# A change to a kernel

A Trainium2 kernel in raw Bass. Each change is traced through the code before it is run; then its result is given, and at the end why.

## The inputs

From the reference program:

~~~python
kernel_name = 'mk_early_fusion_d1_tok_img1024_r4_550f61'
~~~

The reference program's inputs, by name, type and shape:

~~~text
x: float32 [16, 3, 256, 256]
txt: float32 [16, 128, 256]
L0_tok_scharr: float32 [2, 1, 3, 3]
L0_attn_qkv_w: float32 [768, 256]
L0_attn_qkv_b: float32 [768]
L0_attn_proj_w: float32 [256, 256]
L0_attn_proj_b: float32 [256]
L0_ffn_gate_w: float32 [8, 256]
L0_ffn_gate_b: float32 [8]
L0_ffn_w1: float32 [8, 256, 352]
L0_ffn_b1: float32 [8, 352]
L0_ffn_w3: float32 [8, 256, 352]
L0_ffn_b3: float32 [8, 352]
L0_ffn_w2: float32 [8, 352, 256]
L0_ffn_b2: float32 [8, 256]
L0_ffn_sw1: float32 [256, 352]
L0_ffn_sb1: float32 [352]
L0_ffn_sw3: float32 [256, 352]
L0_ffn_sb3: float32 [352]
L0_ffn_sw2: float32 [352, 256]
L0_ffn_sb2: float32 [256]
~~~

## The kernel

This version passes the check below. Parts that the changes do not touch are left out, as marked.

~~~python
from contextlib import ExitStack
import concourse.bass as bass
from concourse import mybir
F32 = mybir.dt.float32
F16 = mybir.dt.float16
U32 = mybir.dt.uint32
I32 = mybir.dt.int32
ALU = mybir.AluOpType
ACT = mybir.ActivationFunctionType
AX = mybir.AxisListType.X
P = 128
IMG = 256
C = 256
KC = C // P
HEADS, HD = 16, 16
QUADS, G = 4, 4
WINDOW = 64
SCALE = HD ** -0.5
# ... lines 19 to 30 left out
BLK = 8
# ... lines 32 to 37 left out
def need(eng, sem, value):
    if not (isinstance(value, int) and value <= 0):
        eng.wait_ge(sem, value)
def program(nc, x, txt, scharr, qkv_w, qkv_b, proj_w, proj_b, gate_w, gate_b, w1, b1, w3, b3, w2, b2,
            sw1, sb1, sw3, sb3, sw2, sb2, k_ident, k_sel, k_own_dx, k_mask_a, k_mask_t, k_aug_k, k_turn_c,
            k_parity, k_before, k_tri, k_ebase, k_tile, out):
# ... lines 44 to 47 left out
    N = T * P
# ... lines 49 to 56 left out
    with ExitStack() as ctx:
# ... lines 58 to 60 left out
        before = sb("before", [P, E, E])
# ... lines 62 to 79 left out
        tile_i = sb("tile_i", [P, E], I32)
        tile_f = sb("tile_f", [P, E])
        back = sb("back", [P, E])
        tile_cum = sb("tile_cum", [1, E])
        tile_red = sb("tile_red", [1, 4, NT])
        tile_tab = sb("tile_tab", [1, 2, NT], I32)
        w1_h = sb("w1_h", [P, EA, KC, HID], F16)
        w1_l = sb("w1_l", [P, EA, KC, HID], F16)
        w3_h = sb("w3_h", [P, EA, KC, HID], F16)
        w3_l = sb("w3_l", [P, EA, KC, HID], F16)
        w2_h = sb("w2_h", [P, EA, HC, C], F16)
        w2_l = sb("w2_l", [P, EA, HC, C], F16)
        with ExitStack() as pa:
            def sa(name, shape, dt=F32):
                return pa.enter_context(nc.sbuf_tensor(name, shape, dt))
            stage = sa("stage", [P, 2 * NW + HC * C])
            nat = stage[:, 0:8 * C].rearrange("p (j c) -> p j c", c=C)
# ... lines 97 to 103 stand in the diff
            taps = sa("taps", [P, 6])
            conv_h = sa("conv_h", [P, 2, 32], F16)
            conv_l = sa("conv_l", [P, 2, 32], F16)
            strip = sa("strip", [P, 2, BLK, IMG], F16)
            bq4 = sa("bq4", [P, 6])
            bv = sa("bv", [P, C])
            pb = sa("pb", [P, C])
            gb = sa("gb", [P, E])
            qkvT_h = sa("qkvT_h", [P, KC, 3 * C], F16)
            qkvT_l = sa("qkvT_l", [P, KC, 3 * C], F16)
            projT_h = sa("projT_h", [P, KC, C], F16)
            projT_l = sa("projT_l", [P, KC, C], F16)
            gateT_h = sa("gateT_h", [P, KC, E], F16)
            gateT_l = sa("gateT_l", [P, KC, E], F16)
            xin = sa("xin", [P, 2, 3, IMG])
            gray = xin[:, :, 0]
            gray_hl = sa("gray_hl", [P, 2, 2, IMG + 2], F16)
# ... lines 121 to 131 left out
            q_n = sa("q_n", [P, 2, N], F16)
            q_h = sa("q_h", [P, 2, 2, N], F16)
            q_l = sa("q_l", [P, 2, N], F16)
            k_h = sa("k_h", [P, 2, N], F16)
            k_l = sa("k_l", [P, 2, N], F16)
            v_pad = sa("v_pad", [P, T, HEADS, 2 * HD])
# ... lines 138 to 142 left out
            mx = sa("mx", [P, 2, T, P], F16)
            k_a = sa("k_a", [P, QUADS, N], F16)
            aug_r = sa("aug_r", [P, N], F16)
            prob = sa("prob", [P, 2, G, N])
# ... lines 147 to 181 left out
            moved = se("moved", [P, E, B * T, 2])
            b2b = se("b2b", [P, E, C])
            xg = se("xg", [P, 2, 2, C])
            xe_h = se("xe_h", [P, 2, KC, TW], F16)
            xe_l = se("xe_l", [P, 2, KC, TW], F16)
            yo = se("yo", [P, 2, 2, C])
            x2c = se("x2c", [P, 2, 2, KC, N], F16)
            h1c = se("h1c", [P, 2, T, C])
            yg = se("yg", [P, 2, T, 2, C])
            idxc = se("idxc", [P, 2, T, 2], U32)
            acc = se("acc", [P, 2, T, C])
            u3 = se("u3", [P, 2, N])
            prd = se("prd", [P, 2, N])
            hs = se("hs", [P, 2, N])
            hT_h = se("hT_h", [P, 2, HC, N], F16)
            hT_l = se("hT_l", [P, 2, HC, N], F16)
        s = {n: ctx.enter_context(nc.semaphore(n)) for n in (
# ... lines 199 to 205 stand in the diff
            "total", "padidx", "padsc", "tab", "tabc",
            "xg0", "xg1", "xT3", "xeh", "xel", "up", "u3", "prod", "silu", "hl", "yps", "yo", "st0", "st1",
            "cx0", "cx1", "ch0", "ch1", "idxc", "g0", "g1", "cup", "cu3", "cprod", "csilu", "chl", "cyps", "gated", "bgated",
            "cacc", "cfirst", "cdone", "co0", "co1")}
        N_CONST, N_CONST2 = 5, 8
        def mm3(out_ap, lh, ll, rh, rl, start, stop):
            nc.tensor.matmul(out_ap, lh, rh, start=start, stop=False)
            nc.tensor.matmul(out_ap, lh, rl, start=False, stop=False)
            return nc.tensor.matmul(out_ap, ll, rh, start=False, stop=stop)
        def row(v):
            return v.rearrange("(a n) -> a n", a=1)
        def rows_of(c):
            return P if c < HC - 1 else HLAST
        def bank_tiles(k):
            return ps[:, FB + k, :].rearrange("p (t d) -> p t d", t=2) if k == 0 else ps[:, FB + 1:FB + 2, 0:C]
        def own_half(v):
            return bass.AP(tensor=v.tensor, offset=v.offset, ap=[v.ap[0], v.ap[1], [4 * HD, HEADS // 2], [3 * HD, 2], [1, HD]])
# ... lines 223 to 246 left out
        def _(sp):
# ... lines 248 to 259 left out
            def strips(n):
                sp.wait_ge(s["gray_st"], 64 + 32 * n + 32)
                for a in range(2):
                    for dx in range(3):
                        line = gray_d[a, 0:DXR, dx:dx + IMG]
                        src = bass.AP(tensor=line.tensor, offset=line.offset, ap=[line.ap[0], [32 * (IMG + 2), BLK], [1, IMG]])
                        sp.dma_start(strip[DXR * dx:DXR * (dx + 1), a], src).then_inc(s["strip"], 16)
            load_x(0)
            sp.dma_start(filt[:, :, :].rearrange("p j n -> p (j n)"), scharr.rearrange("a b c d -> b (a c d)").to_broadcast([P, 18])).then_inc(s["consts_f"], 16)
            for dst, src in ((sel, k_sel), (own_dx, k_own_dx)):
                sp.dma_start(dst[:], src).then_inc(s["consts_f"], 16)
            sp.wait_ge(s["gray_z"], 1)
            for a in range(2):
                sp.dma_start(gray_d[a, 0:1, :], gray_hl[0:1, a, 0, :]).then_inc(s["gray_st"], 16)
                sp.dma_start(gray_d[a, IMG + 1:IMG + 4, :], gray_hl[0:3, a, 0, :]).then_inc(s["gray_st"], 16)
            sp.dma_start(nat[:, 0:6, :], qkv_w.rearrange("(j p) c -> p j c", p=P)).then_inc(s["nat_in"], 16)
            sp.dma_start(ident[:], k_ident).then_inc(s["nat_in"], 16)
            sp.dma_start(nat[:, 6:8, :], proj_w.rearrange("(j p) c -> p j c", p=P)).then_inc(s["nat_in"], 16)
            sp.dma_start(gate_n[:, :], gate_w).then_inc(s["nat_in"], 16)
            sp.dma_start(rows_qb[:, :], qkv_b.rearrange("(j p) -> j p", p=P)).then_inc(s["nat_in"], 16)
            sp.wait_ge(s["pads"], 2)
            for dst, be, bs in ((rows_b1, b1, sb1), (rows_b3, b3, sb3)):
                f = dst[:, :, :].rearrange("e c p -> e (c p)")
                sp.dma_start(f[0:E, 0:HID], be).then_inc(s["rb_in"], 16)
                sp.dma_start(f[E:EA, 0:HID], row(bs)).then_inc(s["rb_in"], 16)
            gray_out(0)
            load_x(1)
            load_txt(0)
# ... lines 288 to 294 stand in the diff
            for dst, src in ((before, k_before), (tri, k_tri), (ebase, k_ebase), (tile_no, k_tile)):
                sp.dma_start(dst[:], src).then_inc(s["consts2"], 16)
            sp.wait_ge(s["strip"], 96)
            gray_out(1)
            sp.wait_ge(s["conv"], 2)
            strips(1)
            def store(n):
                need(sp, s["h1s"], n + 1)
                sp.dma_start(h1_d[n], h1[:, :, :]).then_inc(s["h1_out"], 16)
                need(sp, s["x2l"], n + 1)
                sp.dma_start(x2_d[n], x2[:, :, :, :]).then_inc(s["x2_out"], 16)
            def swap(n, ch):
                sp.wait_ge(s["sum"], 4 * n + 2 * ch + 2)
                need(sp, s["lnd"], 2 * n + ch)
                need(sp, s["aof"], 2 * n + ch)
                for g in range(G):
                    lo, hi = slice(32 * g, 32 * g + HD), slice(32 * g + HD, 32 * g + 2 * HD)
# ... lines 312 to 322 stand in the diff
                    gray_out(i + 2)
# ... lines 324 to 331 stand in the diff
            def rows(dram, r):
                return dram[bass.ds(r, TW), :].rearrange("(t p) d -> p t d", p=P)
            sp.wait_ge(s["total"], 1)
            sp.wait_ge(s["scat"], 96 * B)
            sp.wait_ge(s["x2_out"], 16 * B)
            sp.wait_ge(s["h1_out"], 16 * B)
            sp.wait_ge(s["padidx"], 1)
            for e in range(E):
                behind = sp.value_load(pad_row[0:1, e:e + 1], min_val=0, max_val=E * REGION - TW)
                sp.dma_start(rows(xs_d, behind), zrow[:, :].rearrange("p (a c) -> p a c", a=1).to_broadcast([P, 2, C])).then_inc(s["padsc"], 16)
            sp.wait_ge(s["padsc"], 16 * E)
            sp.wait_ge(s["tab"], 1)
            def load_tile(j, par, used):
                need(sp, s["xT3"], used)
                first = sp.value_load(tile_tab[0:1, 1, bass.ds(j, 1)], min_val=0, max_val=E * REGION - TW)
                sp.dma_start(xg[:, par], rows(xs_d, first)).then_inc(s[f"xg{par}"], 16)
# ... lines 348 to 375 left out
        def _(pe):
# ... lines 377 to 403 left out
            def turn_rows(src, sem):
                for k in range(KC):
                    for t in range(T):
                        last = nc.tensor.transpose(ps[:, FB + k, t * P:(t + 1) * P], src[:, t, k * P:(k + 1) * P], ident[:, :])
                last.then_inc(sem, 1)
            def qk(n, c):
                for k in range(KC):
                    w = slice(c * P, (c + 1) * P)
                    last = mm3(ps[:, FB + (c < 2), 0:N], qkvT_h[:, k, w], qkvT_l[:, k, w], xT_h[:, k, :], xT_l[:, k, :],
                               k == 0, k == KC - 1)
                last.then_inc(s["qk"], 1)
            def by_rows(lh, ll, rh, rl, sem, tiles=range(T)):
                for t in tiles:
                    for k in range(KC):
                        r = slice(t * P, (t + 1) * P)
# ... lines 419 to 422 left out
            def smax(n, q):
                c, pr = q // 2, q % 2
                for at, g in enumerate(ORDER):
                    need(pe, s["exp"], 16 * n + 4 * q - 3 + at)
# ... lines 427 to 430 left out
                for t in range(T):
                    for f in range(2):
                        n0 = t * P + HALF * f
                        lo = max(0, n0 - WINDOW)
                        for g in ORDER:
                            r = slice(32 * g, 32 * g + 32)
                            last = nc.tensor.matmul(ps[HALF * f:HALF * (f + 1), g, (t + 1) * P - (n0 + HALF - lo):(t + 1) * P], q_h[r, pr, c, n0:n0 + HALF],
                                                    k_h[r, c, lo:n0 + HALF], start=False, stop=True, skip_group_check=True)
                last.then_inc(s["smax"], 1)
            def masks(heads):
                for g in heads:
                    nc.tensor.matmul(ps[:, g, 0:N], ident_h[:, :], mask_t[:, :].rearrange("p (a w) -> p a w", a=1).to_broadcast([P, T, P]),
                                     start=True, stop=False, skip_group_check=True)
            def masks_and_turn(n, q):
                pe.wait_ge(s["mx"], 8 * n + 2 * q + 1)
                masks((2, 3))
                pe.wait_ge(s["mx"], 8 * n + 2 * q + 2)
                masks((0, 1))
                for t in range(T):
                    last = nc.tensor.matmul(ps[:, t, N:512], mx[:, q % 2, t, :], ident_h[:, :], start=False, stop=True, skip_group_check=True)
                last.then_inc(s["mxT"], 1)
# ... lines 452 to 458 stand in the diff
                            m0 = j * P + HALF * f
                            w = min(P, N - m0)
                            km, qn = slice(m0, m0 + HALF), slice(m0, m0 + w)
                            for g in ORDER:
                                r = slice(32 * g, 32 * g + 32)
                                kk, qq = ((k_h[r, c, km], q_h[r, pr, c, qn]), (k_l[r, c, km], q_h[r, pr, c, qn]), (k_a[r, q, km], aug_r[r, qn]))[step]
                                last = nc.tensor.matmul(ps[HALF * f:HALF * (f + 1), g, j * P:j * P + w], kk, qq, start=False, stop=step == 2,
                                                        skip_group_check=True)
                last.then_inc(s["st"], 1)
            def attend(n, q):
                need(pe, s["sum"], 4 * n + q)
                pe.wait_ge(s["exp"], 16 * n + 4 * q + G)
                for j in range(T):
                    for f in range(2):
                        m0 = j * P + HALF * f
                        w = min(P, N - m0)
                        for g in range(G):
# ... lines 476 to 478 left out
                last.then_inc(s["av"], 1)
            def gate(n):
                for t in range(T):
                    for k in range(KC):
                        r = slice(t * P, (t + 1) * P)
# ... lines 484 to 495 left out
                last.then_inc(s["pos"], 1)
            def front_x(n):
                pe.wait_ge(s["xn1"], n + 1)
                turn_rows(xn1, s["xT"])
            def value(tiles):
                by_rows(xT_h, xT_l, qkvT_h[:, :, 2 * C:], qkvT_l[:, :, 2 * C:], s["vps"], tiles)
            def tail_logits(n):
                pe.wait_ge(s["x2l"], n + 1)
                gate(n)
            conv(0, 0)
            conv(0, 1)
            pe.wait_ge(s["edge"], 2)
            front_x(0)
            pe.wait_ge(s["xTl"], 1)
            qk(0, 2)
            qk(0, 0)
            pe.wait_ge(s["k_lo"], 1)
# ... lines 513 to 519 stand in the diff
                smax(i, 0)
                if back1:
                    attend(i - 1, 3)
                pe.wait_ge(s["k_lo"], 2 * i + 2)
                pe.wait_ge(s["q_lo"], 2 * i + 2)
                value(range(2))
                masks_and_turn(i, 0)
                value(range(2, T))
                scores(i, 0)
                pe.wait_ge(s["vaug"], 2 * i + 2)
                if back2:
                    position(i - 2)
                if not last:
                    conv(i + 1, 0)
                smax(i, 1)
                attend(i, 0)
                if back2:
                    pe.wait_ge(s["pp"], i - 1)
                if not last:
                    conv(i + 1, 1)
                masks_and_turn(i, 1)
                scores(i, 1)
                if not last:
                    pe.wait_ge(s["edge"], 2 * i + 4)
# ... lines 544 to 550 stand in the diff
                    pe.wait_ge(s["h1"], 2 * i)
                if not last:
                    front_x(i + 1)
                masks_and_turn(i, 2)
                scores(i, 2)
                if not last:
                    pe.wait_ge(s["xTl"], i + 2)
                    qk(i + 1, 2)
                    qk(i + 1, 0)
                smax(i, 3)
                attend(i, 2)
                if not last:
                    pe.wait_ge(s["k_lo"], 2 * i + 3)
                    pe.wait_ge(s["q_lo"], 2 * i + 3)
                if back1:
                    pe.wait_ge(s["xn2"], i)
                    turn_rows(xn2[:, 1 - par], s["xT2"])
                masks_and_turn(i, 3)
                scores(i, 3)
                if back1:
                    tail_logits(i - 1)
                if not last:
                    qk(i + 1, 3)
                if back1:
# ... lines 575 to 581 stand in the diff
            pe.wait_ge(s["pp"], B - 1)
            pe.wait_ge(s["aol"], 2 * B)
            by_rows(aoT_h, aoT_l, projT_h, projT_l, s["pj"])
            pe.wait_ge(s["h1"], 2 * B)
            pe.wait_ge(s["xn2"], B)
            turn_rows(xn2[:, (B - 1) % 2], s["xT2"])
            tail_logits(B - 1)
            pe.wait_ge(s["lgs"], B)
            position(B - 1)
            pe.wait_ge(s["pp"], B)
            nc.tensor.matmul(ps[:, 0, 0:E], tri[:, 1, :], counts[:, :], start=True, stop=True).then_inc(s["total"], 1)
            pe.wait_ge(s["tab"], 1)
            pe.wait_ge(s["w_lo"], 4 * EA)
            def turn_tile(n, par, nth):
                pe.wait_ge(s[f"xg{par}"], nth)
                need(pe, s["xel"], n - 1)
                for t in range(2):
# ... lines 599 to 611 left out
            def down(n, par, t, e, names):
                for c in range(HC):
                    m = rows_of(c)
                    r = slice(t * P, (t + 1) * P)
# ... lines 616 to 663 left out
        def _(act):
# ... lines 665 to 674 left out
            for j in range(8):
                for k in range(KC):
                    at = j * KC + k
                    dst = qkvT_h[:, k, j * P:(j + 1) * P] if j < 6 else projT_h[:, k, (j - 6) * P:(j - 5) * P]
                    nc.scalar.mul(dst, ps[:, at // 4, P * (at % 4):P * (at % 4 + 1)], SCALE if j < 2 else 1.0)
# ... lines 680 to 685 left out
            def root(n, k):
# ... lines 687 to 689 left out
                nc.scalar.activation(lnv[:, k, :], mv[:, k, :, 1], ACT.Ln, bias=eps[:, :]).then_inc(s["lnv" + tag], 1)
                act.wait_ge(s["lnv" + tag], n + 1)
                nc.scalar.activation(rstd[:, k, :], lnv[:, k, :], ACT.Exp, scale=-0.5).then_inc(s["rst" + tag], 1)
            def norm_rows(n, k, src, dst, done):
                act.wait_ge(s["nmr" + str(k + 1)], n + 1)
                for t in range(T):
                    last = nc.scalar.activation(dst[:, t, :], src[:, t, :], ACT.Identity, scale=nwt[:, k, t:t + 1], bias=nmr[:, k, t:t + 1])
                last.then_inc(done, 1)
            def norm1_rows(n):
                need(act, s["xT"], n)
                norm_rows(n, 0, h, xn1, s["xn1"])
            def norm2_rows(n, par):
                need(act, s["scat"], 96 * n - 96)
                norm_rows(n, 1, h1, xn2[:, par], s["xn2"])
            def xt_high(n):
                act.wait_ge(s["xT"], n + 1)
                need(act, s["vps"], n)
# ... lines 707 to 726 stand in the diff
                for g in ORDER:
                    nc.scalar.activation(prob[:, q % 2, g, :], ps[:, g, 0:N], ACT.Exp).then_inc(s["exp"], 1)
            def low_part(n, q):
                act.wait_ge(s["av"], 4 * n + q + 1)
                need(act, s["swap"], 256 * (2 * n + q // 2))
                nc.scalar.copy(sums[:, q % 2, :], ps[:, 4, 0:N]).then_inc(s["low"], 1)
            def row_sums(n, ch):
                act.wait_ge(s["swap"], 256 * (2 * n + ch + 1))
                need(act, s["aof"], 2 * n + ch)
                nc.scalar.activation(rd[:, :], den[:, :], ACT.Ln).then_inc(s["lnd"], 1)
                act.wait_ge(s["lnd"], 2 * n + ch + 1)
                nc.scalar.activation(rd[:, :], rd[:, :], ACT.Exp, scale=-1.0).then_inc(s["rd"], 1)
            def ao_high(n, ch):
                act.wait_ge(s["aof"], 2 * n + ch + 1)
                need(act, s["pj"], n)
                nc.scalar.copy(aoT_h[:, ch, :], aof[:, :]).then_inc(s["aoh"], 1)
            def x2_high(n):
                act.wait_ge(s["xT2"], n + 1)
                need(act, s["x2_out"], 16 * n)
                nc.scalar.copy(x2[:, 0], ps[:, FB:FB + 2, 0:N]).then_inc(s["x2h"], 1)
            def gate_exp(n):
                act.wait_ge(s["lgs"], n + 1)
                nc.scalar.activation(rex[:, :, :], lgs[:, :, :], ACT.Exp).then_inc(s["rexp"], 1)
            gray_high(1)
            root(0, 0)
            norm1_rows(0)
            xt_high(0)
# ... lines 754 to 766 stand in the diff
                low_part(i, 0)
                if back1:
                    row_sums(i - 1, 1)
                if back1:
                    ao_high(i - 1, 1)
                softmax_exp(i, 1)
                if not last:
                    root(i + 1, 0)
                if after_next(i):
                    gray_high(i + 2)
                if not last:
                    norm1_rows(i + 1)
                low_part(i, 1)
                if not last:
                    xt_high(i + 1)
                softmax_exp(i, 2)
                if back1:
                    root(i - 1, 1)
                if not last:
                    k_out(i + 1, 0)
                if back1:
# ... lines 788 to 797 stand in the diff
                softmax_exp(i, 3)
                ao_high(i, 0)
                if back1:
                    gate_exp(i - 1)
            images(act, body)
            low_part(B - 1, 3)
            row_sums(B - 1, 1)
            ao_high(B - 1, 1)
            root(B - 1, 1)
            norm2_rows(B - 1, 1)
            x2_high(B - 1)
            gate_exp(B - 1)
            act.wait_ge(s["tab"], 1)
            def up_bias(n, par, c, e, width, nm):
                m = rows_of(c)
                o = (par + c) % 2
# ... lines 814 to 856 left out
        def _(dve):
# ... lines 858 to 866 left out
            nc.vector.scalar_tensor_tensor(gray, gray, GRAY_R, xin[:, :, 1], ALU.mult, ALU.add).then_inc(s["gsum0"], 1)
            dve.wait_ge(s["gsum0"], 1)
            nc.vector.scalar_tensor_tensor(gray, xin[:, :, 2], GRAY_B, gray, ALU.mult, ALU.add).then_inc(s["gray"], 1)
# ... lines 870 to 876 left out
            link(nc.vector.tensor_reduce(taps[:, :], tap_f[:, :, :], AX, ALU.add))
            link(nc.vector.tensor_scalar(taps[:, :], taps[:, :], 0.5 * GRAY_W[1], None, ALU.mult))
            for q in range(2):
                link(nc.vector.tensor_scalar(conv_f[:, q, :], sel[:, 0, :], taps[:, 3 * q:3 * q + 1], None, ALU.mult))
                for dy in (1, 2):
                    link(nc.vector.scalar_tensor_tensor(conv_f[:, q, :], sel[:, dy, :], taps[:, 3 * q + dy:3 * q + dy + 1], conv_f[:, q, :], ALU.mult, ALU.add))
# ... lines 883 to 887 left out
            for j in range(8):
                for k in range(KC):
                    at = j * KC + k
                    w = slice(j * P, (j + 1) * P) if j < 6 else slice((j - 6) * P, (j - 5) * P)
# ... lines 892 to 897 left out
            def edge_sum(n, f):
# ... lines 899 to 901 left out
                nc.vector.tensor_reduce(h[:, f, :], ps[:, FB + f, :].rearrange("p (q w) -> p w q", q=2), AX, ALU.add, apply_absolute_value=True
                                        ).then_inc(s["edge"], 1)
            def norm_stats(n, k, src):
                tag = str(k + 1)
                need(dve, s["var" + tag], n)
                for t in range(T):
                    ins = nc.vector.bn_stats(stats[:, k, t, :], src[:, t, :])
# ... lines 909 to 914 left out
            def norm_scale(n, k):
# ... lines 916 to 920 left out
                nc.vector.scalar_tensor_tensor(nwt[:, k, :], mv[:, k, :, 1], eps[:, 0:1], nwt[:, k, :], ALU.add, ALU.mult).then_inc(s["nwt" + tag], 1)
                dve.wait_ge(s["nwt" + tag], 3 * n + 2)
                nc.vector.tensor_scalar(nwt[:, k, :], nwt[:, k, :], -0.5, 1.5, ALU.mult, ALU.add).then_inc(s["nwt" + tag], 1)
# ... lines 924 to 934 left out
            def v_out(n):
                dve.wait_ge(s["vps"], n + 1)
                need(dve, s["av"], 4 * n)
                for k, (t0, t1) in enumerate(((0, 2), (2, T))):
                    nc.vector.tensor_tensor(own_half(v_pad[:, t0:t1]), bank_tiles(k).rearrange("p t (a r d) -> p t a r d", a=HEADS // 2, r=2),
                                            bv[:, :].rearrange("p (b a r d) -> p b a r d", b=1, a=HEADS // 2, r=2).to_broadcast(
                                                [P, t1 - t0, HEADS // 2, 2, HD]),
                                            ALU.add).then_inc(s["vaug"], 1)
            def q_low(n, c):
                dve.wait_ge(s["q_ev"], 2 * n + c + 1)
                nc.vector.scalar_tensor_tensor(q_l[:, c, :], ps[:, FB + 1, 0:N], bq4[:, c:c + 1], q_n[:, c, :],
                                               ALU.add, ALU.subtract).then_inc(s["q_lo"], 1)
            def k_low(n, c):
                dve.wait_ge(s["k_hi"], 2 * n + c + 1)
                need(dve, s["st"], 4 * n + 2 * c - 2)
                nc.vector.scalar_tensor_tensor(k_l[:, c, :], ps[:, FB, 0:N], bq4[:, 2 + c:3 + c], k_h[:, c, :],
                                               ALU.add, ALU.subtract).then_inc(s["k_lo"], 1)
            def row_max(n, q):
                need(dve, s["mxT"], 4 * n + q - 1)
                pr = q % 2
                col = HD * (1 - pr)
                dve.wait_ge(s["smax"], 4 * n + q + 1)
                for g in (2, 0):
                    nc.vector.tensor_reduce(mx[:, pr].rearrange("p t (g r) -> p g t r", g=G)[:, g:g + 2, :, col],
                                            ps[:, g:g + 2, 0:N].rearrange("p g (t w) -> p g t w", t=T), AX, ALU.max).then_inc(s["mx"], 1)
            def augment(n, q):
                dve.wait_ge(s["mxT"], 4 * n + q + 1)
                dve.wait_ge(s["q_lo"], 2 * n + q // 2 + 1)
                need(dve, s["st"], 4 * n + q)
                nc.vector.scalar_tensor_tensor(aug_r[:, :].rearrange("p (t w) -> p t w", t=T), q_l[:, q // 2, :].rearrange("p (t w) -> p t w", t=T),
                                               parity[:, q % 2:q % 2 + 1], ps[:, 0:T, N:512], ALU.mult, ALU.subtract).then_inc(s["aug"], 1)
            def total(n, q):
                dve.wait_ge(s["low"], 4 * n + q + 1)
                nc.vector.tensor_tensor(sums[:, q % 2, HALF:N], ps[:, 5, HALF:N], sums[:, q % 2, HALF:N], ALU.add).then_inc(s["sum"], 1)
# ... lines 969 to 972 left out
            def residual(n, par):
# ... lines 974 to 976 left out
                for k, (t0, t1) in enumerate(((0, 2), (2, T))):
                    nc.vector.tensor_tensor(h1[:, t0:t1, :], bank_tiles(k), hp[:, par, t0:t1, :], ALU.add).then_inc(s["h1"], 1)
# ... lines 979 to 1000 left out
            def route_scores(n):
                then = routing(n, 1)
                dve.wait_ge(s["rexp"], n + 1)
                then(nc.vector.tensor_reduce(rsum[:, :], rex[:, :, :], AX, ALU.add))
                then(nc.vector.reciprocal(rinv[:, :], rsum[:, :]))
                then(nc.vector.tensor_tensor(score[:, :, :], rex[:, :, :], per_tile(rinv[:, :], E), ALU.mult))
                then(nc.vector.tensor_tensor(biased[:, :, :], score[:, :, :], gb[:, :].rearrange("p (a e) -> p a e", a=1).to_broadcast([P, T, E]), ALU.add))
                for t in range(T):
                    bi = biased[:, t, :]
                    other = bi.rearrange("p (a e) -> p a e", a=1).to_broadcast([P, E, E])
                    own = bi.rearrange("p (e a) -> p e a", a=1).to_broadcast([P, E, E])
                    nc.vector.tensor_tensor(cmp1[:, t], other, own, ALU.is_gt)
                    ins = nc.vector.tensor_tensor(cmp2[:, t], other, own, ALU.is_equal)
                then(ins)
            def route_choice(n):
# ... lines 1016 to 1018 left out
                then(nc.vector.tensor_tensor(cmp1[:, :, :, :], cmp1[:, :, :, :], cmp2[:, :, :, :], ALU.add))
                then(nc.vector.tensor_reduce(rank[:, :, :], cmp1[:, :, :, :], AX, ALU.add))
# ... lines 1021 to 1025 left out
                then(nc.vector.tensor_reduce(wts[:, bass.ds(n * T, T), :] if not isinstance(n, int) else wts[:, n * T:(n + 1) * T, :],
                                             pickw[:, :, :, :], AX, ALU.add))
# ... lines 1028 to 1035 left out
            def slots(n):
                then = placing(n, 0)
                dve.wait_ge(s["pos"], n + 1)
                then(nc.vector.tensor_tensor(slot[:, :, :], ps[:, FB + 1, N:N + T * E].rearrange("p (t e) -> p t e", t=T),
                                             ebase[:, :].rearrange("p (a e) -> p a e", a=1).to_broadcast([P, T, E]), ALU.add))
                nc.vector.tensor_tensor(pickw[:, :, 0, :], pick[:, :, 0, :], slot[:, :, :], ALU.mult)
                nc.vector.tensor_tensor(pickw[:, :, 1, :], pick[:, :, 1, :], slot[:, :, :], ALU.mult)
                then(nc.vector.tensor_reduce(chosen_n[:, :], chosen[:, :, :].rearrange("p t e -> p e t"), AX, ALU.add))
                nc.vector.tensor_tensor(counts[:, :], counts[:, :], chosen_n[:, :], ALU.add).then_inc(s["pp"], 1)
            def places(n):
                then = placing(n, 2)
                then(nc.vector.tensor_reduce(slot_f[:, :, :], pickw[:, :, :, :], AX, ALU.add))
# ... lines 1048 to 1051 left out
            dve.wait_ge(s["vz"], 1)
# ... lines 1053 to 1058 left out
            dve.wait_ge(s["consts"], 16 * N_CONST)
# ... lines 1060 to 1125 left out
            nc.vector.tensor_tensor(pad_row[:, :], ps[0:1, 0, 0:E], ebase[0:1, :], ALU.add).then_inc(s["padidx"], 1)
            shift_by = TW.bit_length() - 1
            link(nc.vector.tensor_scalar(tile_i[:, :], tot, float(TW - 1), None, ALU.add))
# ... lines 1129 to 1131 left out
            for e in range(1, E):
                link(nc.vector.tensor_tensor(tile_cum[:, e:e + 1], tile_cum[:, e - 1:e], tile_f[0:1, e:e + 1], ALU.add))
# ... lines 1134 to 1138 left out
            link(nc.vector.tensor_reduce(tile_red[:, 0, :], tile_cmp[:, :, :], AX, ALU.add))
            link(nc.vector.tensor_reduce(tile_red[:, 1, :], tile_mul[:, :, :], AX, ALU.add))
# ... lines 1141 to 1146 left out
            link(nc.vector.tensor_tensor(tile_red[:, 3, :], tile_red[:, 3, :], tile_red[:, 1, :], ALU.add))
# ... lines 1148 to 1150 left out
            link(nc.vector.tensor_scalar(back[:, :], tile_f[:, :], float(TW), float(-REGION), ALU.mult, ALU.add))
# ... lines 1152 to 1154 left out
            link(nc.vector.tensor_reduce(place[:, :, :], moved[:, :, :, :].rearrange("p e n k -> p n k e"), AX, ALU.add))
            link(nc.vector.tensor_copy(dest[:, :, :], place[:, :, :]))
            def times(n, par, c, e, width, nm):
# ... lines 1158 to 1163 left out
                nc.vector.scalar_tensor_tensor(prd[0:m, o, 0:width], ps[0:m, 2 * o + 1, 0:width], bias, u3[0:m, o, 0:width],
                                               ALU.add, ALU.mult).then_inc(s[nm + "prod"], 1)
# ... lines 1166 to 1175 left out
            def tile_out(n, par, t, e):
                dve.wait_ge(s["yps"], 2 * n + t + 1)
                if t == 0 and not (isinstance(n, int) and n < 2):
                    dve.wait_ge(s[f"st{par}"], in_slot(n - 2, par))
                nc.vector.tensor_tensor(yo[:, par, t, :], ps[:, 4 + t, 0:C], b2b[:, bass.ds(e, 1), :].rearrange("p a n -> p (a n)"),
                                        ALU.add).then_inc(s["yo"], 1)
# ... lines 1182 to 1217 left out
            def body_c(n, par, last):
                for t in range(T):
# ... lines 1220 to 1226 left out
                    nc.vector.tensor_tensor(acc[:, par, t, :], ps[:, 4 + t, 0:C], h1c[:, par, t, :], ALU.add).then_inc(s["cacc"], 1)
                    if not last:
                        hidden_low(n + 1, 1 - par, t, N, "c")
                dve.wait_ge(s[f"g{par}"], 6 * in_slot(n, par))
                dve.wait_ge(s["cacc"], 3 * n + 3)
                for k in range(2):
                    for t in range(T):
                        w = wts[:, bass.ds(n * T + t, 1), k] if not isinstance(n, int) else wts[:, n * T + t:n * T + t + 1, k]
                        ins = nc.vector.scalar_tensor_tensor(acc[:, par, t, :], yg[:, par, t, k, :], w, acc[:, par, t, :], ALU.mult, ALU.add)
                    if k == 0:
                        ins.then_inc(s["cfirst"], 1)
                        dve.wait_ge(s["cfirst"], n + 1)
                ins.then_inc(s["cdone"], 1)
                if not (isinstance(n, int) and n + 2 >= B):
                    fetch_idx(n + 2, par)
            groups(dve, B, body_c)
        @block.gpsimd
        def _(pool):
            gates = []
            def gate():
# ... lines 1247 to 1252 stand in the diff
                gate()
                nc.gpsimd.tensor_scalar(gray, gray, GRAY_R, None, ALU.mult)
                nc.gpsimd.tensor_scalar(xin[:, :, 2], xin[:, :, 2], GRAY_B, None, ALU.mult).then_inc(s["gsum"], 1)
                pool.wait_ge(s["gsum"], 2 * n - 1)
# ... lines 1257 to 1266 stand in the diff
                need(pool, s["h1"], 2 * n - 2)
                nc.gpsimd.tensor_tensor(hp[:, par], h[:, :, :], pb[:, :].rearrange("p (a c) -> p a c", a=1).to_broadcast([P, T, C]),
                                        ALU.add).then_inc(s["hp"], 1)
            def shared_bias(n):
                pool.wait_ge(s["xn2"], n + 1)
                nc.gpsimd.tensor_tensor(h1[:, :, :], h1[:, :, :], sb2b[:, :].rearrange("p (a c) -> p a c", a=1).to_broadcast([P, T, C]),
                                        ALU.add).then_inc(s["h1s"], 1)
            def ao_low(n, ch):
                pool.wait_ge(s["aoh"], 2 * n + ch + 1)
                need(pool, s["pj"], n)
                nc.gpsimd.tensor_tensor(aoT_l[:, ch, :], aof[:, :], aoT_h[:, ch, :], ALU.subtract).then_inc(s["aol"], 1)
            def gray_low(n):
                pool.wait_ge(s["gray_hi"], n + 1)
                nc.gpsimd.tensor_tensor(gray_hl[:, 1, :, 1:IMG + 1], gray, gray_hl[:, 0, :, 1:IMG + 1], ALU.subtract).then_inc(s["gray_lo"], 1)
            def scatter(n, par):
                pool.wait_ge(s["idx"], (PP_ + 1) * (n + 1))
# ... lines 1283 to 1287 left out
            def weights_in(e):
                a1, a3, a2 = (sw1, sw3, sw2) if e == E else (w1[e], w3[e], w2[e])
                d = stage
                for dst, hi, src in ((d[:, 0:NW].rearrange("p (k n) -> p k n", k=KC), w1_h[:, e], a1.rearrange("(k p) n -> p k n", p=P)),
                                     (d[:, NW:2 * NW].rearrange("p (k n) -> p k n", k=KC), w3_h[:, e], a3.rearrange("(k p) n -> p k n", p=P)),
                                     (d[:, 2 * NW:2 * NW + 2 * C].rearrange("p (k n) -> p k n", k=2), w2_h[:, e, 0:2], a2[0:2 * P].rearrange("(k p) n -> p k n", p=P)),
                                     (d[0:HLAST, 2 * NW + 2 * C:2 * NW + 3 * C], w2_h[0:HLAST, e, 2], a2[2 * P:])):
                    pool.dma_start(dst, src).then_inc(s["w_in"], 16)
                    pool.dma_start(hi, src).then_inc(s["w_in"], 16)
            def weights_split(e, nth, half):
                d = stage
                if half == 0:
                    pool.wait_ge(s["w_in"], 128 * (nth + 1))
                    for w_h, w_l, at in ((w1_h, w1_l, 0), (w3_h, w3_l, NW)):
                        nc.gpsimd.tensor_tensor(w_l[:, e], d[:, at:at + NW].rearrange("p (k n) -> p k n", k=KC), w_h[:, e], ALU.subtract
                                                ).then_inc(s["w_lo"], 1)
                else:
                    nc.gpsimd.tensor_tensor(w2_l[:, e, 0:2], d[:, 2 * NW:2 * NW + 2 * C].rearrange("p (k n) -> p k n", k=2), w2_h[:, e, 0:2], ALU.subtract
                                            ).then_inc(s["w_lo"], 1)
                    nc.gpsimd.tensor_tensor(w2_l[0:HLAST, e, 2], d[0:HLAST, 2 * NW + 2 * C:2 * NW + 3 * C], w2_h[0:HLAST, e, 2], ALU.subtract
                                            ).then_inc(s["w_lo"], 1)
# ... lines 1309 to 1315 stand in the diff
                    ao_low(i - 1, 1)
                if e is not None:
                    weights_split(e, e + 1, 1)
                    if e + 1 < E:
                        weights_in(e + 1)
                if after_next(i):
                    to_gray(i + 2)
                if not last:
                    plus_bias(i + 1, 1 - par)
                if after_next(i):
                    gray_low(i + 2)
                if back2:
                    scatter(i - 2, par)
# ... lines 1329 to 1336 stand in the diff
            pool.wait_ge(s["setup_t"], 1)
            weights_in(E)
# ... lines 1339 to 1345 stand in the diff
            for i in range(B):
                body(i, i % 2, i >= 1, i >= 2, i == B - 1, i if i < E else None)
            ao_low(B - 1, 1)
            scatter(B - 2, 0)
            shared_bias(B - 1)
            scatter(B - 1, 1)
            pool.wait_ge(s["tab"], 1)
            def body_b(j, par, last):
                pool.wait_ge(s["yo"], 2 * j + 2)
                need(pool, s["bgated"], j)
                gate().then_inc(s["bgated"], 1)
                pool.dma_start(ys_d[bass.ds(j * TW, TW), :].rearrange("(t p) d -> p t d", p=P), yo[:, par]).then_inc(s[f"st{par}"], 16)
            groups(pool, NT, body_b)
            pool.wait_ge(s["st0"], 16 * (NT // 2))
            pool.wait_ge(s["st1"], 16 * (NT // 2))
            def gather(n, par):
                pool.wait_ge(s["idxc"], n + 1)
# ... lines 1363 to 1378 left out
def shape_constants(B, T, E):
# ... lines 1380 to 1408 left out
    aug_k = np.zeros((p, QUADS, T * p), np.float16)
    turn_c = np.zeros((p, 2, T, p), np.float16)
    m = np.arange(T * p)
    for g in range(G):
        for q in range(QUADS):
            r = 32 * g + HD * (1 - q % 2)
            sl = slopes[head_of(q, g)]
            aug_k[r, q] = 1
            for j, a in enumerate(parts(sl * m)):
                aug_k[r + 1 + j, q] = a
            for j, a in enumerate(parts(-sl * np.ones(1))):
                aug_k[r + 4 + j, q] = a
        for pr in range(2):
            r = 32 * g + HD * (1 - pr)
            turn_c[:, pr, :, r + 1:r + 4] = -1
            turn_c[:, pr, :, r + 4:r + 7] = -m.reshape(T, p).T[:, :, None]
    par = ((i[:, None] // HD) % 2 == np.arange(2)[None, :]).astype(np.float32)
    before = np.broadcast_to((np.arange(E)[None, :] < np.arange(E)[:, None]).astype(np.float32), (p, E, E)).copy()
# ... lines 1427 to 1432 left out
    return [("ident", eye), ("sel", sel), ("own_dx", own_dx), ("mask_a", mask_a), ("mask_t", mask_t), ("aug_k", aug_k),
            ("turn_c", turn_c), ("parity", par), ("before", before), ("tri", tri), ("ebase", ebase), ("tile", tile)]
# ... lines 1435 to 1451 left out
~~~

## The check

Each version is built for the chip and then run in the instruction-level simulator with its race detector on. The run must end, and the outputs must be finite and agree with the reference within bounds. A version can fail by a data race, a semaphore race, a deadlock, NaN or inf, wrong values, a read of memory that it has not written, or a refusal by the build. The simulator fills memory that was never written with NaN and refuses most reads of bytes that still belong to an earlier tile. The race detector takes semaphore waits and drains, with what follows from them, as order. Queue order serves between TensorE's matmuls and transposes, except in the row-tile case below; on another engine it does not order a compute instruction's write after an earlier compute instruction's read, whatever the distance. It also counts as data races, when nothing orders them, two engines on one PSUM bank and 32-partition quadrant, reads included; two matmuls from different row tiles of one tiling mode into one bank and quadrant; and two Pool instructions in which different Q7 cores both read or both write the same 16 partitions, the cores being counted from each operand's start partition. A wait on an engine's compute instruction covers its earlier compute instructions. Most reads of SBUF or PSUM bytes last written under another tensor's name are refused, padding included.

## Change 1, to the kernel above

~~~diff
--- before.py
+++ after.py
@@ -97,7 +97,6 @@
             ident_h = sa("ident_h", [P, P], F16)
             mask_a = sa("mask_a", [P, HEADS, 2, P], F16)
             mask_t = sa("mask_t", [P, P], F16)
-            aug_k = sa("aug_k", [P, QUADS, N], F16)
             parity = sa("parity", [P, 2])
             filt = sa("filt", [P, 6, 3])
             own_dx = sa("own_dx", [P, 3])
@@ -199,7 +198,7 @@
             "consts", "consts2", "consts_f", "nat_in", "rb_in", "pads", "ones", "ident_h", "setup_t", "setup_h", "setup_l",
             "bias_done", "filt_done", "chain", "w_in", "w_hi", "w_lo",
             "x_in", "txt_in", "gsum", "gsum0", "gray", "gray_hi", "gray_lo", "gray_z", "gray_st", "strip", "conv", "edge", "hp", "var1", "rst1", "xn1", "xT", "xTh", "xTl",
-            "qk", "q_ev", "vps", "vaug", "q_hi", "k_hi", "q_lo", "k_lo", "k_m", "k_au", "smax", "mx", "mxT", "low", "sum", "swap", "aug", "st", "exp", "av",
+            "qk", "q_ev", "vps", "vaug", "q_hi", "k_hi", "q_lo", "k_lo", "k_au", "smax", "mx", "mxT", "low", "sum", "swap", "aug", "st", "exp", "av",
             "vz", "nwt1", "nwt2", "nws1", "nws2", "nmr1", "nmr2", "lnv1", "lnv2", "lnd", "rd", "aof", "aoh", "aol", "pj", "h1", "var2", "rst2", "xn2", "xT2", "x2h", "x2l",
             "lg", "lgs", "rexp", "chosen", "pos", "rt", "pp", "idx", "h1s", "h1_out", "x2_out", "scat",
             "stat1", "stat2",
@@ -288,7 +287,7 @@
             for dst, src in ((mask_a, k_mask_a), (mask_t, k_mask_t)):
                 sp.dma_start(dst[:], src).then_inc(s["consts"], 16)
             strips(0)
-            for dst, src in ((parity, k_parity), (aug_k, k_aug_k), (mx, k_turn_c)):
+            for dst, src in ((parity, k_parity), (k_a, k_aug_k), (mx, k_turn_c)):
                 sp.dma_start(dst[:], src).then_inc(s["consts"], 16)
             for dst, src in ((bv, row(qkv_b[2 * C:3 * C])), (pb, row(proj_b)), (sb2b, row(sb2)), (gb, row(gate_b))):
                 sp.dma_start(dst[:, :], src.to_broadcast([P, src.shape[1]])).then_inc(s["consts2"], 16)
@@ -312,11 +311,23 @@
                     for dst, src in ((den[lo, :], sums[hi, 0, :]), (den[hi, :], sums[lo, 1, :]),
                                      (num[lo, :], sums[lo, 0, :]), (num[hi, :], sums[hi, 1, :])):
                         sp.dma_start(dst, src).then_inc(s["swap"], 16)
+            def halves(n, c):
+                sp.wait_ge(s["q_ev"], 2 * n + c + 1)
+                for pr in range(2):
+                    for g in range(G):
+                        own = slice(32 * g + HD * pr, 32 * g + HD * (pr + 1))
+                        sp.dma_start(q_h[own, pr, c, :], q_n[own, c, :]).then_inc(s["q_hi"], 16)
+                sp.wait_ge(s["k_hi"], 2 * n + c + 1)
+                for pr in range(2):
+                    for g in range(G):
+                        own = slice(32 * g + HD * pr, 32 * g + HD * (pr + 1))
+                        sp.dma_start(k_a[own, 2 * c + pr, :], k_h[own, c, :]).then_inc(s["k_au"], 16)
             def body(i, par, back1, back2, last):
                 if not last:
                     load_txt(i + 1)
                 if after_next(i):
                     load_x(i + 2)
+                halves(i, 1)
                 if back1:
                     swap(i - 1, 1)
                 if after_next(i):
@@ -324,8 +335,13 @@
                 swap(i, 0)
                 if after_next(i):
                     strips(i + 2)
+                if not last:
+                    halves(i + 1, 0)
                 if back1:
                     store(i - 1)
+            sp.wait_ge(s["vz"], 2)
+            sp.wait_ge(s["consts"], 16 * N_CONST)
+            halves(0, 0)
             images(sp, body)
             swap(B - 1, 1)
             store(B - 1)
@@ -452,7 +468,7 @@
             def scores(n, q):
                 c, pr = q // 2, q % 2
                 pe.wait_ge(s["aug"], 4 * n + q + 1)
-                pe.wait_ge(s["k_au"], 2 * n + c + 1)
+                pe.wait_ge(s["k_au"], 128 * (2 * n + c + 1))
                 for step in range(3):
                     for j in range(T):
                         for f in range(2):
@@ -513,7 +529,7 @@
             pe.wait_ge(s["q_lo"], 1)
             qk(0, 3)
             qk(0, 1)
-            pe.wait_ge(s["q_hi"], 2)
+            pe.wait_ge(s["q_hi"], 128)
             pe.wait_ge(s["consts"], 16 * N_CONST)
             pe.wait_ge(s["consts2"], 16 * N_CONST2)
             def body(i, par, back1, back2, last):
@@ -544,7 +560,7 @@
                 if back1:
                     pe.wait_ge(s["aol"], 2 * i)
                     by_rows(aoT_h, aoT_l, projT_h, projT_l, s["pj"])
-                pe.wait_ge(s["q_hi"], 4 * i + 4)
+                pe.wait_ge(s["q_hi"], 128 * (2 * i + 2))
                 smax(i, 2)
                 attend(i, 1)
                 if back1:
@@ -575,7 +591,7 @@
                     pe.wait_ge(s["lgs"], i)
                 if not last:
                     qk(i + 1, 1)
-                    pe.wait_ge(s["q_hi"], 4 * i + 6)
+                    pe.wait_ge(s["q_hi"], 128 * (2 * i + 3))
             images(pe, body)
             attend(B - 1, 3)
             position(B - 2)
@@ -707,20 +723,13 @@
                 nc.scalar.copy(xT_h[:, :, :], ps[:, FB:FB + 2, 0:N]).then_inc(s["xTh"], 1)
             def k_out(n, c):
                 act.wait_ge(s["qk"], 4 * n + 2 * c + 1)
+                need(act, s["k_au"], 128 * (2 * n + c - 1))
                 nc.scalar.activation(k_h[:, c, :], ps[:, FB, 0:N], ACT.Identity, bias=bq4[:, 2 + c:3 + c]).then_inc(s["k_hi"], 1)
             def q_out(n, c):
                 act.wait_ge(s["qk"], 4 * n + 2 * c + 2)
                 need(act, s["q_lo"], 2 * n + c - 1)
+                need(act, s["q_hi"], 128 * (2 * n + c - 1))
                 nc.scalar.activation(q_n[:, c, :], ps[:, FB + 1, 0:N], ACT.Identity, bias=bq4[:, c:c + 1]).then_inc(s["q_ev"], 1)
-            def q_high(n, c):
-                act.wait_ge(s["q_ev"], 2 * n + c + 1)
-                for pr in range(2):
-                    nc.scalar.activation(q_h[:, pr, c], q_n[:, c, :], ACT.Copy, scale=parity[:, pr:pr + 1]).then_inc(s["q_hi"], 1)
-            def k_mask(n, c):
-                act.wait_ge(s["k_hi"], 2 * n + c + 1)
-                for pr in range(2):
-                    last = nc.scalar.activation(k_a[:, 2 * c + pr, :], k_h[:, c, :], ACT.Copy, scale=parity[:, pr:pr + 1])
-                last.then_inc(s["k_m"], 1)
             def softmax_exp(n, q):
                 act.wait_ge(s["st"], 4 * n + q + 1)
                 need(act, s["av"], 4 * n + q - 1)
@@ -754,13 +763,9 @@
             act.wait_ge(s["consts"], 16 * N_CONST)
             k_out(0, 0)
             q_out(0, 0)
-            q_high(0, 0)
-            k_mask(0, 0)
             def body(i, par, back1, back2, last):
                 k_out(i, 1)
                 q_out(i, 1)
-                q_high(i, 1)
-                k_mask(i, 1)
                 if back1:
                     low_part(i - 1, 3)
                 softmax_exp(i, 0)
@@ -788,10 +793,7 @@
                     norm2_rows(i - 1, 1 - par)
                 if not last:
                     q_out(i + 1, 0)
-                    q_high(i + 1, 0)
                 row_sums(i, 0)
-                if not last:
-                    k_mask(i + 1, 0)
                 low_part(i, 2)
                 if back1:
                     x2_high(i - 1)
@@ -1247,6 +1249,7 @@
                 gates.append(len(gates))
                 return nc.gpsimd.tensor_tensor(one_p[:, gates[-1]:gates[-1] + 1], zero[:, :], zero[:, :], ALU.add)
             nc.gpsimd.memset(v_pad[:, :, :, :], 1.0).then_inc(s["vz"], 1)
+            nc.gpsimd.memset(q_h[:, :, :, :], 0.0).then_inc(s["vz"], 1)
             pool.wait_ge(s["ones"], 1)
             def to_gray(n):
                 pool.wait_ge(s["x_in"], 32 * n + 32)
@@ -1257,10 +1260,6 @@
                 nc.gpsimd.tensor_tensor(gray, gray, xin[:, :, 1], ALU.add).then_inc(s["gsum"], 1)
                 pool.wait_ge(s["gsum"], 2 * n)
                 nc.gpsimd.tensor_tensor(gray, gray, xin[:, :, 2], ALU.add).then_inc(s["gray"], 1)
-            def k_aug(n, c):
-                pool.wait_ge(s["k_m"], 2 * n + c + 1)
-                nc.gpsimd.tensor_tensor(k_a[:, 2 * c:2 * c + 2, :], k_a[:, 2 * c:2 * c + 2, :], aug_k[:, 2 * c:2 * c + 2, :], ALU.add
-                                        ).then_inc(s["k_au"], 1)
             def plus_bias(n, par):
                 pool.wait_ge(s["edge"], 2 * n + 2)
                 pool.wait_ge(s["txt_in"], 16 * n + 16)
@@ -1309,7 +1308,6 @@
                     pool.wait_ge(s["w_lo"], 4 * (nth + 1))
             PP_ = 4
             def body(i, par, back1, back2, last, e):
-                k_aug(i, 1)
                 if e is not None:
                     weights_split(e, e + 1, 0)
                 if back1:
@@ -1329,8 +1327,6 @@
                 ao_low(i, 0)
                 if back1:
                     shared_bias(i - 1)
-                if not last:
-                    k_aug(i + 1, 0)
             gray_low(0)
             to_gray(1)
             gray_low(1)
@@ -1339,7 +1335,6 @@
             pool.wait_ge(s["consts2"], 16 * N_CONST2)
             pool.wait_ge(s["consts"], 16 * N_CONST)
             plus_bias(0, 0)
-            k_aug(0, 0)
             weights_split(E, 0, 0)
             weights_split(E, 0, 1)
             weights_in(0)
~~~

### Trace

1. The hunks in order.
- Setup: tile `aug_k` is dropped, and semaphore `k_m` goes too.
- SP constants: `k_aug_k` is loaded straight into `k_a`, under `consts`.
- SP: new `halves(n, c)` makes 8 DMAs `q_n` → `q_h` (`q_hi`, 128 in all), then 8 DMAs `k_h` → `k_a` (`k_au`, 128). It is called as (0,0), then (i,1) and (i+1,0) in each body. SP first waits for `vz` 2 and all of `consts`.
- PE: waits on `k_au` and `q_hi` are rescaled to 128 per group.
- ACT: `q_high` and `k_mask` are removed; `k_out` and `q_out` gain `need` on `k_au` and `q_hi`.
- Pool: `q_h` memset to 0, second increment of `vz`; `k_aug` is removed.

2. Are the values of `k_a` the same? Old: `k_h * parity + aug_k`. `parity[:, pr]` is 1 where `(i // 16) % 2 == pr`, which is rows `32*g + HD*pr` for 16 rows, exactly `own`. `aug_k` fills `r = 32*g + HD*(1 - q % 2)` and up, inside the other half. With `q = 2*c + pr` the copy touches only own rows, so the augmentation rows loaded once survive all images. Equal.

3. Values of `q_h`: own rows are copied and the others stay 0 from the memset. The indices `[own, pr, c, :]` match the readers' `q_h[r, pr, c, ...]`. The fp16 copy does not cast, so SP may issue it. Equal.

4. Who initialises first? `k_a` is loaded by SP under `consts`; the five increments are mask_a, mask_t, parity, k_a and mx, and `N_CONST = 5`. SP waits 80 before `halves(0, 0)`, so the own-row overwrite follows the load. `q_h` is zeroed by Pool, and `sp.wait_ge(s["vz"], 2)` precedes the copies. The DVE wait `vz` 1 is still met by the first memset, and both increments come from one FIFO engine. PE learns of the zero rows through `q_hi`, whose DMAs follow SP's wait. Initialisation is sound.

5. Overwriting `q_h` and `k_a` while PE reads an earlier image. For c = 0 of image i+1, `q_ev` and `k_hi` need `qk(i+1, 2)` and `qk(i+1, 0)`, which PE issues after `scores(i, 2)`; the last c = 0 readers are `smax(i, 1)` and `scores(i, 1)`. For c = 1, `qk(i+1, 3)` and `qk(i+1, 1)` stand after `scores(i, 3)`. Those waits on PE cover its earlier reads. Closed.

6. Overwriting the sources. `q_out(1, 0)` waits for `q_hi` 128*(2+0-1) = 128, and group (0,0) ends at 128; `q_out(1, 1)` waits 256, where (0,1) ends. The `k_au` numbers are alike. The counts are arithmetically right. For `q_out(1, 0)`, `qk(1, 0)` already follows PE's wait for 256.

7. Deadlock? In body i SP waits for `q_ev` 2i+2 before `swap(i-1, 1)`. `q_out(i, 1)` needs `qk(i, 1)`, at the end of PE's body i-1, before `attend(i-1, 3)` which feeds that swap; no cycle. `halves(i+1, 0)` comes after `swap(i, 0)`, which needs `attend(i, 1)`; that stands before `front_x(i+1)` on PE. PE waits for 128*(2i+3) only after `qk(i+1, 1)`, and SP's copies there need `q_out(i+1, 0)`. `store(i-1)` comes after them. First trip: SP waits `conv` 2, met by `conv(0, 0)` and `conv(0, 1)` before `front_x(0)`. No cycle appears in the printed lines; the waits inside `load_x` and `load_txt` are left out.

8. Can a wait be met by the wrong increments? `q_hi` is shared by all groups. Each DMA has 16 partitions outermost, spread over 16 DMA engines. The Trainium skill's DMA page states that engines finish independently, that completion is not FIFO per issuer, and that two DMAs in flight on one semaphore can let a count pass before the earlier has landed. PE's first wait is `pe.wait_ge(s["q_hi"], 128)`, meant for (0,0). Can group (0,1) be in flight then? SP issues it after `q_ev` ≥ 2. `q_out(0, 1)` needs `qk` 4, `need` of `q_lo` with 0 and `need` of `q_hi` with 128*0 = 0; both needs vanish. `qk` 4 comes from `qk(0, 1)`, which PE issues before its wait for 128. `halves` itself never waits for `q_hi` or `k_au`. So group (0,1)'s 128 increments are unordered with PE's wait at 128, and a mixture, such as 112 of (0,0) plus 16 of (0,1), meets it.

9. Does another line close that? SP's waits between the groups are `k_hi` ≥ 1, the waits in `load_txt(1)` and `load_x(2)` (left out), and `q_ev` ≥ 2. Those loads serve text and image buffers, and no printed line ties either to `q_hi`. On ACT, `k_out(0, 1)` has `need(act, s["k_au"], 0)`, also nothing. By contrast `swap` holds the next group back with `need(sp, s["lnd"], 2 * n + ch)`, and `lnd` follows ACT's wait for the whole previous `swap` group. The new copies have no such hold.

10. `k_au` alike: `scores(0, 0)` waits for 128, while group (0,1) needs only `k_hi` 2, which `qk(0, 3)` makes possible before `scores(0, 0)`. The pattern recurs: for (i+1,0) PE waits 128*(2i+3) just after `qk(i+1, 1)` has enabled the next group. The wait 128*(2i+2) is safe, since (i+1,0) needs a later `qk`.

11. Removed ACT work: `q_high`'s wait on `q_ev` served only its own read; `q_low` still waits for `q_ev` and `k_low` for `k_hi`. Removed Pool `k_aug` waited for `k_m` alone. SBUF shrinks by one tile. DMAs touch SBUF only.

12. Weighing: values, initialisation, reuse and progress hold. The fault met first is PE's wait for `q_hi` 128, which increments of (0,1) can meet, followed by the same on `k_au`. The shared count makes the wait itself ambiguous, so a semaphore race is expected before the data race that would follow from it. The remaining doubt is whether the detector takes DMAs of one queue as completing in order. The forecast is a semaphore race.

Verdict before the run: it fails with a semaphore race (chance of passing: 23 in 100).

### Result

The version failed with a semaphore race.

~~~text
SemaphoreRace: SP (I-138) increments semaphore 140:q_hi from 128 to 144 and is not ordered after PE (I-2035)'s wait for it >= 128, which can be met by SP (I-114) (incremented it to 16), SP (I-115) (incremented it to 32), SP (I-116) (incremented it to 48), SP (I-117) (incremented it to 64), SP (I-118) (incremented it to 80), SP (I-119) (incremented it to 96), SP (I-120) (incremented it to 112), SP (I-121) (incremented it to 128) and also by SP (I-115) (incremented it to 32), SP (I-116) (incremented it to 48), SP (I-117) (incremented it to 64), SP (I-118) (incremented it to 80), SP (I-119) (incremented it to 96), SP (I-120) (incremented it to 112), SP (I-121) (incremented it to 128) and this update: on hardware the wait may pass after either.
~~~

## Trying a fix

Step 8 found this: SP's I-138 is the first copy of `halves(0, 1)`, taking `q_hi` from 128 to 144 beside PE's wait for 128; step 10 gives the `k_au` twin. SP must await every earlier group on each count before adding, at the one place where all groups are issued.

~~~diff
--- before.py
+++ after.py
@@ -314,4 +314,5 @@
             def halves(n, c):
                 sp.wait_ge(s["q_ev"], 2 * n + c + 1)
+                need(sp, s["q_hi"], 128 * (2 * n + c))
                 for pr in range(2):
                     for g in range(G):
@@ -319,4 +320,5 @@
                         sp.dma_start(q_h[own, pr, c, :], q_n[own, c, :]).then_inc(s["q_hi"], 16)
                 sp.wait_ge(s["k_hi"], 2 * n + c + 1)
+                need(sp, s["k_au"], 128 * (2 * n + c))
                 for pr in range(2):
                     for g in range(G):
~~~

Group (n, c) has exactly 2n + c groups before it, each worth 128, so the new waits need only copies already issued and add no cycle. Every later increment then follows all those that PE's or ACT's wait counted, which makes it safe on both semaphores. No space changes. The remaining risk is a fault behind this one, in a left-out line or in the reuse of `q_h` and `k_a`; the printed waits appear to cover that, so a pass is expected. Chance of passing: 84 in 100.

The patched version passed the check.

The run confirms that both waits in `halves` build, end and leave no race; the patched version was not run on a chip. The patch cures the fault: each group's increments now follow those counted before. It gives up the overlap of one group's copies with the next group's on the same semaphore. "SP must await every earlier group" is too strong: increments ordered after PE's wait would be safe too.

## Why change 1 failed

The deciding rule: an increment that a wait did not count, and that can stand in for one it counted, is safe only if it is ordered after that wait or after the increments that the wait counted. The Trainium skill's DMA page gives the ground: two DMAs in flight on one semaphore can fill each other's count.

Before the change, ACT's `q_high` raised `q_hi` and Pool's `k_aug` raised `k_au`, each by 1 per instruction and each on one engine's queue.

A chip can be harmed: PE may read rows of `q_h` that have not landed, as the page reports for shared semaphores. Not run here.

The trace in hindsight. The forecast was right. Step 8 decided it, with the zero `need` values and the mixture of two groups. One detail in step 10 is false: "group (0,1) needs only `k_hi` 2". Its `k_a` copies also stand behind `sp.wait_ge(s["q_ev"], 2 * n + c + 1)`, that is `q_ev` 2, so `qk(0, 1)` is needed too; PE issues it before `scores(0, 0)`, so the race stays. The result settles step 12's doubt for this wait: the detector does not take the increments of these DMAs of one queue as landing in order. Step 7 left the waits inside `load_x` and `load_txt` open; the patched version, which keeps them, ran to the end.

To carry over. When in-order engine instructions are replaced by DMAs counted on one semaphore, check for each wait whether the next group's DMAs can be issued before that wait has passed and before the counted DMAs have completed; if so, the count does not say which group has landed.
